# A change to a kernel

A Trainium2 kernel in raw Bass. Each change is traced through the code before it is run; then its result is given, and at the end why.

## The inputs

From the reference program:

~~~python
kernel_name = 'mk_adaln_d2_jaxref_r4_ce3a7d'
~~~

The reference program's inputs, by name, type and shape:

~~~text
L0_attn_x: float32 [8, 1024, 256]
L0_attn_Wq: float32 [256, 256]
L0_attn_bq: float32 [256]
L0_attn_Wk: float32 [256, 256]
L0_attn_bk: float32 [256]
L0_attn_Wv: float32 [256, 256]
L0_attn_bv: float32 [256]
L0_attn_Wo: float32 [256, 256]
L0_attn_bo: float32 [256]
L0_attn_Wpk: float32 [256, 256]
L0_attn_bpk: float32 [256]
L0_attn_Wpq: float32 [256, 256]
L0_attn_bpq: float32 [256]
L0_attn_rel_emb: float32 [256, 256]
L0_ffn_w_gate: float32 [704, 256]
L0_ffn_w_up: float32 [704, 256]
L0_ffn_w_down: float32 [256, 704]
L0_c: float32 [8, 256]
L0_wmod: float32 [256, 1536]
L1_attn_in_proj_w: float32 [2, 1024, 256]
L1_attn_conv_w: float32 [2, 512, 4]
L1_attn_conv_b: float32 [2, 512]
L1_attn_x_proj_w: float32 [2, 48, 512]
L1_attn_dt_proj_w: float32 [2, 512, 16]
L1_attn_dt_proj_b: float32 [2, 512]
L1_attn_A_log: float32 [2, 512, 16]
L1_attn_Dskip: float32 [2, 512]
L1_attn_out_proj_w: float32 [2, 256, 512]
L1_attn_ln_w: float32 [2, 256]
L1_attn_ln_b: float32 [2, 256]
L1_ffn_w_gate: float32 [704, 256]
L1_ffn_w_up: float32 [704, 256]
L1_ffn_w_down: float32 [256, 704]
L1_c: float32 [8, 256]
L1_wmod: float32 [256, 1536]
~~~

## The kernel

This version passes the check below. Parts that the changes do not touch are left out, as marked.

~~~python
import math
import concourse.bass as bass
from concourse import mybir
from contextlib import ExitStack
FP32 = mybir.dt.float32
BF16 = mybir.dt.bfloat16
U32 = mybir.dt.uint32
ALU = mybir.AluOpType
ACT = mybir.ActivationFunctionType
AX = mybir.AxisListType
P = 128
D = 256
DC = D // P
HEADS = 16
DK = D // HEADS
SPAN = 128
INNER = 2 * D
IC = INNER // P
STATE = 16
TAPS = 4
RANK = DK
LAYERS = 2
FFN = 704
FC = -(-FFN // P)
BLOCK = 16
# ... lines 26 to 28 left out
MAGIC_STEP = 0.75 * 2.0 ** 22
BANK = 512
def ge(eng, sem, value):
    if not (isinstance(value, int) and value <= 0):
        eng.wait_ge(sem, value)
class Tile:
# ... lines 35 to 39 left out
    def plus(self, k):
        return Tile(self.j + (self.u + k) // 2, (self.u + k) % 2)
class Steps:
    def __init__(self, eng, sem, base=0):
        self.eng, self.sem, self.base, self.n = eng, sem, base, 0
# ... lines 45 to 56 left out
    for step, src, out, tmp, amax, scale, inv, rows, width in jobs:
        step.issued(v.tensor_reduce(amax, blocks(src), axis=AX.X, op=ALU.max, apply_absolute_value=True))
    for step, src, out, tmp, amax, scale, inv, rows, width in jobs:
        step.wait()
        step.issued(v.tensor_scalar(scale, amax, 1.0 / 6.0, 1e-12, ALU.mult, ALU.max))
    for step, src, out, tmp, amax, scale, inv, rows, width in jobs:
        step.wait()
        step.issued(v.tensor_scalar(amax, scale, 1.0 + 2.0 ** -22, None, ALU.mult))
    for step, src, out, tmp, amax, scale, inv, rows, width in jobs:
        step.wait()
        step.issued(v.reciprocal(inv, amax))
    for step, src, out, tmp, amax, scale, inv, rows, width in jobs:
# ... lines 69 to 71 left out
    for step, src, out, tmp, amax, scale, inv, rows, width in jobs:
        step.wait()
        step.issued(v.tensor_scalar(tmp.bitcast(U32), out.bitcast(U32), 0x7F800000, None, ALU.bitwise_and))
    for step, src, out, tmp, amax, scale, inv, rows, width in jobs:
        step.wait()
        step.issued(v.tensor_scalar(tmp, tmp, 1.0, 1.5 * 2.0 ** 22, ALU.max, ALU.mult))
    for step, src, out, tmp, amax, scale, inv, rows, width in jobs:
        step.wait()
        step.issued(v.tensor_tensor(out, out, tmp, ALU.add))
    for step, src, out, tmp, amax, scale, inv, rows, width in jobs:
# ... lines 82 to 104 left out
def turn_weights(nc, name, ident, jobs):
    with ExitStack() as ctx:
# ... lines 107 to 111 left out
        scale = ctx.enter_context(nc.sbuf_tensor(f"{name}_scale", [P, wide // BLOCK], FP32))
        inv = ctx.enter_context(nc.sbuf_tensor(f"{name}_inv", [P, wide // BLOCK], FP32))
        turned = ctx.enter_context(nc.psum_tensor(f"{name}_turned", [P, 2, 2 * BANK], FP32))
# ... lines 115 to 128 left out
        def _(dve):
            step = Steps(dve, chain)
            for k, (src, how, _) in enumerate(jobs):
# ... lines 132 to 135 left out
                if how == "fp4":
# ... lines 137 to 140 left out
                    last = fp4_scale(nc.vector, o, scale[0:r, 0:nb], r, w)
                elif how is None:
                    last = nc.vector.tensor_copy(o, a)
                else:
                    last = nc.vector.tensor_scalar(o, a, how, None, ALU.mult)
                last.then_inc(ready, 1)
        @block.tensor
        def _(pe):
            for k, (src, _, dests) in enumerate(jobs):
# ... lines 150 to 152 left out
                for c in range(len(dests)):
                    cw = min(P, w - c * P)
                    last = nc.tensor.transpose(turned[0:cw, k % 2, c * P:c * P + r],
# ... lines 156 to 158 left out
        def _(act):
            for k, (src, _, dests) in enumerate(jobs):
                r, w = src.shape
                act.wait_ge(flipped, k + 1)
                for c, dest in enumerate(dests):
                    cw = min(P, w - c * P)
                    last = nc.scalar.activation(dest, turned[0:cw, k % 2, c * P:c * P + r], ACT.Copy)
                last.then_inc(kept, 1)
def modulation_phase(nc, name, cond, w_mod, ident, mods, columns):
# ... lines 168 to 170 left out
    with ExitStack() as ctx:
        def sb(n, shape, dt=FP32):
            return ctx.enter_context(nc.sbuf_tensor(f"{name}_{n}", shape, dt))
        def sem(n):
            sems.append(ctx.enter_context(nc.semaphore(f"{name}_{n}")))
            return sems[-1]
# ... lines 177 to 184 left out
        mod_ps = ctx.enter_context(nc.psum_tensor(f"{name}_mod_ps", [batches, W], FP32))
# ... lines 186 to 231 left out
        def _(dve):
            dve.wait_ge(s_mod, 1)
            step = Steps(dve, s_chain)
            for a in range(2):
                shift, scale, gate = (mod_ps[:, (3 * a + k) * D:(3 * a + k + 1) * D] for k in range(3))
# ... lines 237 to 242 left out
                last = nc.vector.tensor_tensor(row[:, a, 2, :], size[:, :], sign[:, :], ALU.mult)
# ... lines 244 to 252 left out
VW = 32
# ... lines 254 to 264 left out
def position_tables(nc, relT, relT_back, w_pk, w_pq, b_pk, b_pq, scale, split_dram,
                    key_ext, query_ext, key_edge, query_edge, head_mask, table_dram):
    sems = []
    with ExitStack() as ctx:
        def sb(n, shape, dt=FP32):
            return ctx.enter_context(nc.sbuf_tensor(f"pos_{n}", shape, dt))
        def sem(n):
            sems.append(ctx.enter_context(nc.semaphore(f"pos_{n}")))
            return sems[-1]
        rel = sb("rel", [P, 2, DC, EXT])
        w = sb("w", [P, 2, DC, D])
        bias = sb("bias", [P, 2, DC])
# ... lines 277 to 321 left out
        def _(act):
# ... lines 323 to 325 left out
            for k in range(2):
                for f in range(DC):
                    ge(act, s_mm, k * DC + f + 1)
                    nc.scalar.activation(full[:, k, f, :], ps[:, k, f, :], ACT.Identity,
                                         bias=bias[:, k, f:f + 1], scale=scale if k else 1.0).then_inc(s_full, 1)
# ... lines 331 to 342 left out
        def _(dve):
            step = Steps(dve, s_chain)
            ge(dve, s_mask, 3)
            for k, edge, ends in ((0, key_edge, (0, EXT - 2)), (1, query_edge, (EXT - 2, 0))):
                for f in range(DC):
# ... lines 348 to 351 left out
                    for j, (to, width, first) in enumerate(DIFFERENCES[k]):
                        at = ends[j if k == 0 else 1 - j]
# ... lines 354 to 360 left out
def attention_stage(nc, x, columns, wqT, wkT, wvT, bq, bk, bv, scale, ident, key_edge, query_edge,
# ... lines 362 to 367 left out
    with ExitStack() as ctx:
        def sb(n, shape, dt=FP32):
            return ctx.enter_context(nc.sbuf_tensor(f"st_{n}", shape, dt))
        def pb(n, shape, dt=FP32):
            return ctx.enter_context(nc.psum_tensor(f"st_{n}", shape, dt))
        def sem(n):
            sems.append(ctx.enter_context(nc.semaphore(f"st_{n}")))
            return sems[-1]
        w = sb("w", [P, 3, DC, D])
        bias = sb("bias", [P, 2, DC])
# ... lines 378 to 477 left out
        def _(dve):
            ge(dve, s_w, 16 * 6)
            ge(dve, s_vpad, 2)
            def batch(b):
# ... lines 482 to 502 left out
                for side in range(2):
                    for f in range(DC):
                        for g in range(NH):
                            k = (side * DC + f) * NH + g
                            cols = slice(g * BANK, (g + 1) * BANK)
# ... lines 508 to 512 left out
                    for g in range(NH):
                        cols = slice(g * BANK, (g + 1) * BANK)
# ... lines 515 to 570 left out
        def _(act):
# ... lines 572 to 574 left out
            def batch(b):
# ... lines 576 to 585 left out
                for side in range(2):
                    for f in range(DC):
                        for g in range(NH):
                            k = (side * DC + f) * NH + g
                            ge(act, s_qk, b * NPROJ + k + 1)
                            nc.scalar.activation(full[:, side, f, g * BANK:(g + 1) * BANK], qk_ps[:, k % 2, :],
                                                 ACT.Identity, bias=bias[:, side, f:f + 1],
                                                 scale=1.0 if side else scale).then_inc(s_full, 1)
# ... lines 594 to 601 left out
def attention_loop(nc, ident, key_ext, query_ext, q_st, kl_st, kr_st, v_st, table_dram, ctx_dram, heads, T):
# ... lines 603 to 608 left out
    GROUP = BANK // P
# ... lines 610 to 612 left out
    SUM = BANK - GROUP * VW
    sems = []
    with ExitStack() as ctx:
        def sb(n, shape, dt=FP32):
            return ctx.enter_context(nc.sbuf_tensor(f"at_{n}", shape, dt))
        def pb(n, shape, dt=FP32):
            return ctx.enter_context(nc.psum_tensor(f"at_{n}", shape, dt))
        def sem(n):
            sems.append(ctx.enter_context(nc.semaphore(f"at_{n}")))
            return sems[-1]
# ... lines 623 to 654 left out
        def _(sp):
# ... lines 656 to 667 left out
            def load_skew(n1, u1, part):
                a, z = PARTS[part]
                ge(sp, s_tw[part], n1 * (16 * (z - a)) + 16 * (z - a))
                for side, a1, z1, first, to, width in (
                        (0, a, z, 3 * P, P, 2 * P), (1, a, z, P - 1, 0, 2 * P),
                        (0, max(a, 1), z, P, 0, P), (1, a, min(z, TT - 1), 4 * P - 1, 2 * P, P)):
                    sp.dma_start(skew[:, u1, side, a1:z1, to:to + width],
                                 skewed(u1, side, a1, z1, first, width)).then_inc(s_sk[part], 16)
# ... lines 676 to 826 left out
        def _(act):
# ... lines 828 to 832 left out
            def exps(m1, i):
                ge(act, s_max, m1 + 1)
                ge(act, s_T, m1 * 2 - 2)
                nc.scalar.activation(probs[:, i % 2, :], s_ps[:, i % 2, :], ACT.Exp, bias=nmax[:, i % 2:i % 2 + 1],
                                     scale=1.0).then_inc(s_exp, 1)
# ... lines 838 to 868 left out
        def _(dve):
            def maxima(m1, i, u):
# ... lines 871 to 875 left out
                nc.vector.tensor_tensor(near, near, skew[:, u, 0, i, c0:c0 + (hi - lo) * P], ALU.add).then_inc(s_add, 1)
# ... lines 877 to 885 left out
            def normalise(group, n0, u0, more=1):
# ... lines 887 to 889 left out
                summed = c_ps[:, SUM:SUM + GROUP * VW].rearrange("p (t d) -> p t d", d=VW)
                nc.vector.reciprocal(share[:, :], summed[:, :, DK]).then_inc(s_share, 1)
                ge(dve, s_share, done + 1)
                o = out[:, u0, group * GROUP * DK:(group + 1) * GROUP * DK].rearrange("p (t d) -> p t d", d=DK)
                nc.vector.tensor_tensor(o, summed[:, :, 0:DK], share[:, :].unsqueeze(2).to_broadcast([P, GROUP, DK]),
                                        ALU.mult).then_inc(s_out, 1)
            lanes = ident[:, :].rearrange("p (a d) -> p d a", d=VW)
            nc.vector.tensor_reduce(pick[:, :], lanes, axis=AX.X, op=ALU.add).then_inc(s_pick, 1)
# ... lines 898 to 916 left out
def attention_output(nc, x_in, x_out, mods, ctx_dram, woT, bo, ident, batches):
# ... lines 918 to 920 left out
    with ExitStack() as ctx:
        def sb(n, shape, dt=FP32):
            return ctx.enter_context(nc.sbuf_tensor(f"ao_{n}", shape, dt))
        def sem(n):
            sems.append(ctx.enter_context(nc.semaphore(f"ao_{n}")))
            return sems[-1]
# ... lines 927 to 938 left out
        s_o, s_b, s_g, s_y, s_st = sem("product"), sem("biased"), sem("gated"), sem("y"), sem("stored")
# ... lines 940 to 965 left out
        def _(dve):
            ge(dve, s_w, 16 * (2 + batches))
            def batch(b):
# ... lines 969 to 974 left out
                for t in range(TT):
                    ge(dve, s_o, b * TT + t + 1)
                    nc.vector.tensor_tensor(res[:, t % 2, :], o_ps[:, t % 2, 0:D], bo_row[:, :], ALU.add).then_inc(s_b, 1)
                    ge(dve, s_b, b * TT + t + 1)
                    nc.vector.tensor_tensor(res[:, t % 2, :], res[:, t % 2, :],
                                            gate[:, bass.ds(b, 1), :].rearrange("p a d -> p (a d)"), ALU.mult).then_inc(s_g, 1)
                    ge(dve, s_g, b * TT + t + 1)
                    nc.vector.tensor_tensor(yt[:, t, :], res[:, t % 2, :], xt[:, t, :], ALU.add).then_inc(s_y, 1)
# ... lines 983 to 1022 left out
def attention_phase(nc, x_in, x_out, mods, columns, a, ident, batches):
# ... lines 1024 to 1026 left out
    scale = 1.0 / math.sqrt(DK * 3)
# ... lines 1028 to 1034 left out
    with ExitStack() as ctx:
        def sb(n, shape, dt=FP32):
            return ctx.enter_context(nc.sbuf_tensor(f"att_{n}", shape, dt))
# ... lines 1038 to 1048 left out
def ffn_phase(nc, name, x_in, x_out, mods, w_gate, w_up, w_down, ident, batches):
# ... lines 1050 to 1054 left out
    with ExitStack() as ctx:
        def sb(n, shape, dt=FP32):
            return ctx.enter_context(nc.sbuf_tensor(f"{name}_{n}", shape, dt))
        def pb(n, shape, dt=FP32):
            return ctx.enter_context(nc.psum_tensor(f"{name}_{n}", shape, dt))
        def sem(n):
            sems.append(ctx.enter_context(nc.semaphore(f"{name}_{n}")))
            return sems[-1]
# ... lines 1063 to 1169 left out
        def _(pool):
# ... lines 1171 to 1175 left out
            def body(t, early, ahead, norm, turn, middle, hturn, last):
# ... lines 1177 to 1180 left out
                if ahead:
                    k, u = t3.n, t3.u
                    pool.wait_ge(s_centered, k + 1)
                    pool.tensor_tensor(xn[:, u, :], xn[:, u, :], mod_row(t3, 0), ALU.mult).then_inc(s_scaled, 1)
                if norm:
                    pool.tensor_scalar(xscale[:, :], xamax[:, t2.u, :], 1.0 / 6.0, 1e-12, ALU.mult, ALU.max).then_inc(s_xscale, 1)
                if ahead:
                    k, u = t3.n, t3.u
                    pool.wait_ge(s_scaled, k + 1)
                    pool.tensor_tensor(xn[:, u, :], xn[:, u, :], mod_row(t3, 1), ALU.add).then_inc(s_xn, 1)
# ... lines 1191 to 1193 left out
                if last:
# ... lines 1195 to 1197 left out
                    pool.tensor_tensor(res[:, u, :], res[:, u, :], xr[:, u, :], ALU.add).then_inc(s_res, 1)
                if middle:
                    pool.tensor_scalar(hscale[:, :], hamax[:, t.u, :], 1.0 / 6.0, 1e-12, ALU.mult, ALU.max).then_inc(s_hscale, 1)
                if early:
# ... lines 1202 to 1204 left out
                    pool.tensor_tensor(rstd[:, 0:1], mean_var[:, 1:2], eps[:, :], ALU.add).then_inc(s_vareps, 1)
# ... lines 1206 to 1209 left out
                    pool.tensor_tensor(shift[:, :], shift[:, :], rstd[:, 1:2], ALU.mult).then_inc(s_shift, 1)
# ... lines 1211 to 1222 left out
        def _(dve):
# ... lines 1224 to 1227 left out
            def body(t, early, ahead, norm, turn, middle, hturn, last):
# ... lines 1229 to 1236 left out
                if middle:
# ... lines 1238 to 1242 left out
                    v.tensor_tensor(h[:, :].rearrange("p (a w) -> p a w", a=2),
                                    gate[:, u, :].rearrange("p (a w) -> p a w", a=2),
                                    gu_ps[:, 2:4, 0:HALF], ALU.mult).then_inc(s_h, 1)
# ... lines 1246 to 1287 left out
                if last:
# ... lines 1289 to 1291 left out
                    v.tensor_tensor(res[:, u, :], out_ps[:, 0:D], mod_row(t0, 2), ALU.mult).then_inc(s_gated, 1)
# ... lines 1293 to 1304 left out
        def _(pe):
            def body(t, early, ahead, norm, turn, middle, hturn, last):
# ... lines 1307 to 1335 left out
                if turn:
# ... lines 1337 to 1340 left out
                    for w, at in ((wg, 0), (wu, 2)):
# ... lines 1342 to 1346 left out
                        mm.then_inc(s_gate if at == 0 else s_gu, 1)
            run(pe, body)
        @block.scalar
        def _(act):
            act.wait_ge(s_magic, 1)
            def body(t, early, ahead, norm, turn, middle, hturn, last):
# ... lines 1353 to 1358 left out
                if ahead:
# ... lines 1360 to 1363 left out
                    nc.scalar.activation(xn[:, u, :], x[:, u, :], ACT.Identity, bias=shift[:, :],
                                         scale=rstd[:, 1:2]).then_inc(s_centered, 1)
                if norm:
                    act.wait_ge(s_xchain, t.plus(2).n * QSTEPS + AT_MASK)
                    nc.scalar.activation(xtmp[:, :], xtmp[:, :], ACT.Identity, bias=magic[:, :],
                                         scale=MAGIC_STEP).then_inc(s_xstep, 1)
# ... lines 1370 to 1379 left out
                if middle:
                    act.wait_ge(s_hchain, t.n * QSTEPS + AT_MASK)
                    nc.scalar.activation(htmp[:, :], htmp[:, :], ACT.Identity, bias=magic[:, :],
                                         scale=MAGIC_STEP).then_inc(s_hstep, 1)
                if turn:
                    t1 = t.plus(1)
# ... lines 1386 to 1391 left out
SLOTS = IC * STATE
# ... lines 1393 to 1395 left out
AT_OUT, AT_OUT_ACT = (11, 13, 16, 18), (17, 19, 22, 24)
AT_DTK, AT_DTK_ACT = (52, 2, 15, 32), (56, 8, 21, 38)
AT_DTK_DVE, AT_DTK_POOL = (58, 11, 23, 40), (59, 12, 24, 41)
AT_Z, AT_Z_ACT = (40, 43, 54, 56), (46, 49, 60, 62)
# ... lines 1400 to 1417 stand in the diff
        super().__init__(j, u)
        self.n_static = n_static
    def plus(self, k):
        t = super().plus(k)
        return Item(t.j, t.u, None if self.n_static is None else self.n_static + k)
def first_body(k):
    return k.n_static == -1
def mamba_weights(nc, name, w, layer, ident, wx, diag, skip, wz, xpT, dtT, outT, cols, a_neg):
    sems = []
    with ExitStack() as ctx:
        taps = ctx.enter_context(nc.sbuf_tensor(f"{name}_taps", [P, IC, TAPS], FP32))
        a_exp = ctx.enter_context(nc.sbuf_tensor(f"{name}_a_exp", [P, IC, STATE], FP32))
# ... lines 1430 to 1435 left out
        def _(sp):
# ... lines 1437 to 1443 left out
            sp.dma_start(cols[:, :, :], w["cols"][layer]).then_inc(loaded, 16)
# ... lines 1445 to 1447 left out
        def _(act):
            act.wait_ge(loaded, 16 * 8)
            nc.scalar.activation(a_exp[:, :, :], a_exp[:, :, :], ACT.Exp).then_inc(exp_done, 1)
        @block.vector
        def _(dve):
# ... lines 1453 to 1458 left out
            nc.vector.tensor_scalar(a_neg[:, :, :], a_exp[:, :, :], -1.0, None, ALU.mult).then_inc(made, 1)
            dve.wait_ge(made, 1)
def mamba_layer(nc, name, layer, x_src, x_base, x_dst, mods, w, ident, batches):
    T = x_src.shape[0] // batches
    assert T == 2 * BANK
    items = 2 * batches
    QT = BANK // P
    first, last = layer == 0, layer == LAYERS - 1
    bc_dram = nc.dram_tensor(f"{name}_bc_rows", (2, 2 * STATE, BANK), FP32, kind="Internal").ap()
    with ExitStack() as ctx:
        def sb(n, shape, dt=FP32):
            return ctx.enter_context(nc.sbuf_tensor(f"{name}_{n}", shape, dt))
        def pb(n, shape, dt=FP32):
            return ctx.enter_context(nc.psum_tensor(f"{name}_{n}", shape, dt))
        sems = []
        def sem(n):
            sems.append(ctx.enter_context(nc.semaphore(f"{name}_{n}")))
            return sems[-1]
# ... lines 1477 to 1483 left out
        cols = sb("cols", [P, 3, IC])
        a_neg = sb("a_neg", [P, IC, STATE])
        mamba_weights(nc, f"{name}_w", w, layer, ident, wx, diag, skip, wz, xpT, dtT, outT, cols, a_neg)
        nrow = 2 if first else 1
# ... lines 1488 to 1499 left out
        one, minus_one = sb("one", [P, 1]), sb("minus_one", [P, 1])
        zeros = sb("zeros", [P, TAPS - 1])
        xT = sb("xT", [P, DC, BANK])
        xc = sb("xc", [P, 2, BANK + TAPS - 1])
        edge = sb("edge", [P, IC, TAPS - 1])
# ... lines 1505 to 1525 stand in the diff
        s_const, s_set, s_mod = sem("const_loaded"), sem("const_set"), sem("mod_loaded")
        s_src, s_xres = sem("src_loaded"), sem("xres_loaded")
        s_hchain, s_hrs, s_hrow, s_xin = (sem(n) for n in ("hchain", "h_rstd", "h_rows", "xin_kept"))
        s_T, s_Tc, s_xc, s_xcc = sem("x_turned"), sem("x_turned_kept"), sem("xc"), sem("xc_kept")
        s_cv, s_cvc, s_u = sem("conv"), sem("conv_kept"), sem("u_done")
        s_xd, s_xdc, s_bcs = sem("xdbl"), sem("xdbl_kept"), sem("bc_stored")
        s_bc = [sem(f"bc_loaded{q}") for q in range(4)]
        s_dp, s_dpc, s_achain, s_ln, s_vchain, s_dt, s_dtu = (sem(n) for n in (
            "dtproj", "dtproj_read", "act_chain", "log_done", "log_added", "dt_done", "dtu_done"))
# ... lines 1535 to 1541 stand in the diff
        s_res, s_st = sem("res"), sem("stored")
        HSTEPS = 3
        OSTEPS = 4 if not last else 6
        s_rows = s_hrow if first else s_src
        rows = QT // 2
        RING = [("T", 0, 1), ("T", 1, 1), ("dt", 1, 0), ("xc", 0, 1), ("xc", 1, 1), ("conv", 0, 1), ("out", 0, -1),
# ... lines 1548 to 1550 left out
        PER = {"dt": (s_dpc, IC), "out": (s_oc, QT), "z": (s_zc, IC), "T": (s_Tc, 2), "xc": (s_xcc, IC), "conv": (s_cvc, IC),
               "xd": (s_xdc, 1)}
        def ring_bank(kind, i, k, rel):
            at = RING.index((kind, i, rel))
            return (at + len(RING) * k.u) % 2
        def ring_free(pe, kind, i, k, rel, head, scan, tail):
            here = {1: head, 0: scan, -1: tail}
            at = RING.index((kind, i, rel)) - 2
            while at >= 0 and not here[RING[at][2]]:
                at -= 2
            if at >= 0:
                kd, idx, r = RING[at]
                item = k.plus(r)
            else:
                if first_body(k):
                    return
                at += len(RING)
                if k.n_static is not None and k.n_static == items:
                    while RING[at][2] == 1:
                        at -= 2
                kd, idx, r = RING[at]
                item = k.plus(r - 1)
            s, per = PER[kd]
            ge(pe, s, item.n * per + idx + 1)
        def state(s1):
# ... lines 1576 to 1581 stand in the diff
            body(Item(0, 0, 0), True, True, True, False)
            if items > 2:
                body(Item(0, 1, 1), True, True, True, True)
                body(Item(1, 0, 2), True, True, True, True)
            if items > 4:
                with eng.Fori(1, items // 2 - 1) as j:
                    body(Item(j, 1), True, True, True, True)
                    body(Item(j + 1, 0), True, True, True, True)
            body(Item(items // 2 - 1, 1, items - 1), False, False, True, True)
            body(Item(items // 2, 0, items), False, False, False, True)
# ... lines 1592 to 1594 left out
        def _(sp):
            for i in range(2):
                sp.dma_start(ln[:, i, :], w["ln"][layer, i:i + 1, :].to_broadcast([P, D])).then_inc(s_const, 16)
            def item_rows(ap, t):
                return ap[bass.ds((t.n % items) * BANK, BANK), :].rearrange("(t p) d -> p t d", p=P)
# ... lines 1600 to 1607 left out
            def body(k, ahead, head, scan, tail):
                if tail:
                    t = k.plus(-1)
                    if last:
# ... lines 1612 to 1615 left out
                if tail:
                    t = k.plus(-1)
                    sp.wait_ge(s_res, t.n + 1)
                    sp.dma_start(item_rows(x_dst, t), o_sb[:, :, :]).then_inc(s_st, 16)
                if ahead:
                    load_rows(k.plus(2))
                if head:
                    t = k.plus(1)
                    sp.wait_ge(s_xdc, t.n + 1)
                    sp.dma_start(bc_dram[t.u], xd[RANK:RANK + 2 * STATE, :]).then_inc(s_bcs, 16)
                    sp.wait_ge(s_bcs, t.n * 16 + 16)
                    for q in range(4):
# ... lines 1628 to 1635 stand in the diff
            run(sp, body)
            sp.wait_ge(s_st, 16 * items)
            sp.wait_ge(s_src, 16 * (items + 1))
            if first:
                sp.wait_ge(s_mod, 16 * (batches + 1))
        @block.gpsimd
        def _(pool):
            pool.memset(half[:, :], -0.5).then_inc(s_set, 1)
            pool.memset(one[:, :], 1.0).then_inc(s_set, 1)
# ... lines 1645 to 1649 left out
            def norm_scale(t, side, done):
                at = t.n * 2
                pool.tensor_tensor(rstd[:, side, 0, :], mv[:, side, :, 1], eps[:, :], ALU.add).then_inc(s_norm[side], 1)
                pool.tensor_tensor(shift[:, side, :], mv[:, side, :, 0], minus[:, :], ALU.mult)
                pool.wait_ge(s_norm[side], at + 1)
                pool.tensor_tensor(rstd[:, side, 1, :], rstd[:, side, 0, :], half[:, :], ALU.pow).then_inc(s_norm[side], 1)
                pool.wait_ge(s_norm[side], at + 2)
                pool.tensor_tensor(shift[:, side, :], shift[:, side, :], rstd[:, side, 1, :], ALU.mult).then_inc(done, 1)
            def body(k, ahead, head, scan, tail):
                for s in range(SLOTS):
                    c, n = divmod(s, STATE)
                    if scan:
                        if n == 0:
                            pool.wait_ge(s_dtu, k.n * IC + c + 1)
                        if c == 0 and n % 4 == 0:
                            pool.wait_ge(s_bc[n // 4], k.n * 32 + 32)
                        ge(pool, s_scan, k.n * SLOTS + s - RINGS + 1)
                        pool.tensor_tensor(bx[:, s % RINGS, :], dtu[:, c, :], bc[:, 0, n, :], ALU.mult).then_inc(s_bx, 1)
# ... lines 1668 to 1688 stand in the diff
                        if scan and s - i in AT_DTK_POOL[1:]:
                            step(k, AT_DTK_POOL.index(s - i))
                        if head and s - i == AT_DTK_POOL[0]:
                            step(k.plus(1), 0)
                    if tail and s == AT_ONORM + 3:
                        t = k.plus(-1)
                        pool.wait_ge(s_ochain, t.n * OSTEPS + 2)
                        norm_scale(t, 1, s_ors)
                    if tail and s == (AT_RES_LAST if last else AT_RES):
                        t = k.plus(-1)
                        if first:
                            pool.wait_ge(s_xin, t.n + 1)
                        pool.wait_ge(s_ochain, (t.n + 1) * OSTEPS)
                        pool.tensor_tensor(o_sb[:, :, :], o_sb[:, :, :], xin[:, t.u if first else 1, :, :],
                                           ALU.add).then_inc(s_res, 1)
                    if ahead and first and s == AT_LN + 3:
                        t = k.plus(2)
# ... lines 1706 to 1709 left out
        def _(dve):
            dve.wait_ge(s_const, 16 * 2)
            def times_c(k, s):
                t, s1 = (k, s - 1) if s > 0 else (k.plus(-1), SLOTS - 1)
                c, n = divmod(s1, STATE)
                m = t.n * SLOTS + s1
                dve.wait_ge(s_scan, m + 1)
# ... lines 1717 to 1727 stand in the diff
                for i in range(QT):
                    ins = nc.vector.bn_stats(stats[:, side, i, :], x[:, i, :])
                return ins
            def norm_aggr(side):
                nc.vector.memset(spare[:, :], 0.0)
                for i in range(QT):
                    ins = nc.vector.bn_aggr(mv[:, side, i, :], stats[:, side, i, :])
                return ins
            def mod_row(i):
# ... lines 1737 to 1743 stand in the diff
                    c, n = divmod(s, STATE)
                    m = k.n * SLOTS + s
                    if scan:
                        dve.wait_ge(s_dA, m + 1)
                        if s in TIMES_C_POOL:
                            ge(dve, s_gp, k.n * TC_POOL + slots_before(s, True) - 1)
# ... lines 1750 to 1756 stand in the diff
                        if s > 0 and c == 0 and (n - 1) % 4 == 0:
                            dve.wait_ge(s_bc[(n - 1) // 4], k.n * 32 + 32)
                        times_c(k, s)
                    if tail and s == AT_Y[3]:
                        combine(b, IC - 1)
                    if scan and s in AT_DTK_DVE[1:]:
                        softplus_sum(k, AT_DTK_DVE.index(s))
                    if scan and s in AT_Y[:3]:
                        combine(k, AT_Y.index(s))
                    if tail:
# ... lines 1767 to 1773 left out
                        if s == AT_OSCALE:
                            dve.wait_ge(s_ocen, b.n * 2 + 2)
                            nc.vector.tensor_tensor(o_sb[:, :, :], o_sb[:, :, :],
                                                    ln[:, 0:1, :].to_broadcast([P, QT, D]), ALU.mult).then_inc(s_ochain, 1)
                        if s == AT_OSCALE + 1:
                            dve.wait_ge(s_ochain, done + 3)
                            nc.vector.tensor_tensor(o_sb[:, :, :], o_sb[:, :, :],
                                                    ln[:, 1:2, :].to_broadcast([P, QT, D]), ALU.add).then_inc(s_ochain, 1)
                        if last and s == AT_OSCALE + 2:
                            dve.wait_ge(s_ochain, done + 4)
                            dve.wait_ge(s_xres, b.n * 48 + 48)
                            nc.vector.tensor_tensor(o_sb[:, :, :], o_sb[:, :, :], xin[:, 0, :, :],
                                                    ALU.add).then_inc(s_ochain, 1)
                        if last and s == AT_OSCALE + 3:
                            dve.wait_ge(s_ochain, done + 5)
                            nc.vector.tensor_tensor(o_sb[:, :, :], o_sb[:, :, :], mod_row(0), ALU.mult).then_inc(s_ochain, 1)
                    if ahead and first:
# ... lines 1791 to 1797 left out
                        if s == AT_HSCALE:
                            dve.wait_ge(s_hcen, a2.n * 2 + 2)
                            dve.wait_ge(s_mod, a2.j * 16 + 16)
                            nc.vector.tensor_tensor(src[:, :, :], src[:, :, :], mod_row(0), ALU.mult).then_inc(s_hchain, 1)
                        if s == AT_HSCALE + 1:
                            dve.wait_ge(s_hchain, done + 3)
                            nc.vector.tensor_tensor(src[:, :, :], src[:, :, :], mod_row(1), ALU.add).then_inc(s_hrow, 1)
# ... lines 1805 to 1808 left out
        def _(pe):
            def body(k, ahead, head, scan, tail):
# ... lines 1811 to 1833 left out
                for s in range(SLOTS):
# ... lines 1835 to 1852 left out
                    if head and s in AT_T:
                        i = AT_T.index(s)
                        if i == 0:
                            pe.wait_ge(s_rows, (a.n + 1) if first else (a.n * 16 + 16))
                        ring_free(pe, "T", i, k, 1, *flags)
                        for f in range(DC):
                            for r in range(rows):
                                mm = nc.tensor.transpose(
                                    ring[:, ring_bank("T", i, k, 1), (f * rows + r) * P:(f * rows + r + 1) * P],
                                    src[:, i * rows + r, f * P:(f + 1) * P], ident[:, :])
# ... lines 1863 to 1868 left out
                    if head and s == AT_XDBL:
                        pe.wait_ge(s_u, a.n + 1)
                        ring_free(pe, "xd", 0, k, 1, *flags)
                        for c in range(IC):
                            mm = nc.tensor.matmul(ring[0:RANK + 2 * STATE, ring_bank("xd", 0, k, 1), :], xpT[:, c, :],
# ... lines 1874 to 1876 left out
                        dt_proj(a, 0, 1)
                    if s > 0 and scan or s == 0 and tail:
                        t, s1 = (k, s - 1) if s > 0 else (b, SLOTS - 1)
                        c, n = divmod(s1, STATE)
# ... lines 1881 to 1892 stand in the diff
            nc.scalar.preload_act_table_set(EXP_LN)
            act.wait_ge(s_set, 6)
            def body(k, ahead, head, scan, tail):
                b, a = k.plus(-1), k.plus(1)
# ... lines 1897 to 1915 stand in the diff
                                                   scale=rstd[:, side, 1, i:i + 1])
                    return ins
                for s in range(SLOTS):
                    c, n = divmod(s, STATE)
                    if scan:
# ... lines 1921 to 1927 stand in the diff
                    if scan and s - 1 in AT_DTK_ACT[1:]:
                        log_steps(k, AT_DTK_ACT.index(s - 1))
                    if scan and s == AT_SILU_Z:
                        act.wait_ge(s_zc, k.n * IC + IC)
                        nc.scalar.activation(sz[:, k.u, :, :], sz[:, k.u, :, :], ACT.Silu).then_inc(s_sz, 1)
                        nc.scalar.preload_act_table_set(EXP_LN)
                    if tail and s in AT_OUT_ACT:
# ... lines 1935 to 1938 left out
                        nc.scalar.activation(o_sb[:, i, :], ring[:, ring_bank("out", i, k, -1), 0:D],
                                             ACT.Copy).then_inc(s_oc, 1)
                    if head and s in AT_Z_ACT:
# ... lines 1942 to 1945 left out
                        nc.scalar.activation(sz[:, a.u, i, :], ring[:, ring_bank("z", i, k, 1), :], ACT.Copy).then_inc(s_zc, 1)
# ... lines 1947 to 1968 left out
                    if head and s in AT_CONV_ACT:
# ... lines 1970 to 1974 left out
                        nc.scalar.activation(u[:, a.u, i, :], ring[:, ring_bank("conv", i, k, 1), :], ACT.Identity,
                                             bias=cols[:, 0, i:i + 1]).then_inc(s_cvc, 1)
# ... lines 1977 to 1999 left out
def network(nc, a, y, batches):
# ... lines 2001 to 2005 left out
    with ExitStack() as ctx:
        ident = ctx.enter_context(nc.sbuf_tensor("ident", [P, P], FP32))
        make_identity(nc, ident)
        with nc.sbuf_tensor("columns", [P, 2, DC, batches], FP32) as columns:
# ... lines 2010 to 2050 left out
~~~

## The check

Each version is built for the chip and then run in the instruction-level simulator with its race detector on. The run must end, and the outputs must be finite and agree with the reference within bounds. A version can fail by a data race, a semaphore race, a deadlock, NaN or inf, wrong values, a read of memory that it has not written, or a refusal by the build. The simulator fills memory that was never written with NaN and refuses most reads of bytes that still belong to an earlier tile.

## Change 1, to the kernel above

~~~diff
--- before.py
+++ after.py
@@ -1400,18 +1400,37 @@
 AT_U = 45
 AT_SILU_Z = 12
 AT_XDBL, AT_XDBL_ACT = 47, 53
-AT_Y = (29, 38, 54, 4)
+AT_Y = (29, 38, 54, 7)
 AT_ONORM, AT_OCENTER, AT_OSCALE = 26, (33, 34), 44
 AT_RES, AT_RES_LAST = 47, 50
 AT_XIN = 50
 AT_LN, AT_HCENTER, AT_HSCALE = 53, (58, 59), 61
 RINGS = 4
-DA_RING = 2
+DA_RING, DA_PSUM = 4, 2
+G_DVE, G_POOL = 3, 2
 TIMES_C_POOL = tuple(s for s in range(IC * STATE) if s * 18 // (IC * STATE) != (s + 1) * 18 // (IC * STATE))
 POOL_LAG = 3
+SUM_LAG_POOL = 5
 def slots_before(s, pool):
     return sum((i in TIMES_C_POOL) == pool for i in range(s))
 TC_DVE, TC_POOL = slots_before(IC * STATE, False), slots_before(IC * STATE, True)
+def sum_order(s):
+    return (s + (SUM_LAG_POOL if s in TIMES_C_POOL else 1), s in TIMES_C_POOL)
+def sums_to(s, first=False, last=False):
+    at, pool = sum_order(s)
+    n = 0
+    for i in range(IC * STATE):
+        i_at, i_pool = sum_order(i)
+        n += (i_at, i_pool) <= (at, pool)
+        if not first:
+            n -= (i_at - IC * STATE, i_pool) > (at, pool)
+        if not last:
+            n += (i_at + IC * STATE, i_pool) <= (at, pool)
+    return n
+def last_summed(c):
+    return max(range(c * STATE, (c + 1) * STATE), key=sum_order)
+def turned_over(i, ring, count):
+    return i - ring if i >= ring else max(range(i % ring, count, ring)) - count
 EXP_LN = "natural_log_exp_and_others"
 class Item(Tile):
     def __init__(self, j, u, n_static=None):
@@ -1505,21 +1524,20 @@
         u = sb("u", [P, 2, IC, BANK])
         sz = sb("sz", [P, 2, IC, BANK])
         xd = sb("xd", [RANK + 2 * STATE, BANK])
-        v = sb("v", [P, BANK])
-        e = sb("e", [P, BANK])
         p1 = sb("p1", [P, BANK])
         q1 = sb("q1", [P, BANK])
-        lnp = sb("lnp", [P, BANK])
         dt = sb("dt", [P, IC, BANK])
         dtu = sb("dtu", [P, IC, BANK])
         bc = sb("bc", [P, 2, STATE, BANK])
         bx = sb("bx", [P, RINGS, BANK])
-        g = sb("g", [P, RINGS, BANK])
+        g_dve = sb("g_dve", [P, G_DVE, BANK])
+        g_pool = sb("g_pool", [P, G_POOL, BANK])
+        dA_sb = sb("dA_sb", [P, DA_RING - DA_PSUM, BANK])
         carry = sb("carry", [P, SLOTS])
         yz = sb("yz", [P, IC, BANK])
         o_sb = sb("o_sb", [P, QT, D])
         hs_sb = sb("hs_sb", [P, 2, BANK])
-        dA = pb("dA", [P, DA_RING, BANK])
+        dA = pb("dA", [P, DA_PSUM, BANK])
         hs = pb("hs", [P, 2, BANK])
         y_ps = pb("y_ps", [P, 2, BANK])
         ring = pb("ring", [P, 2, BANK])
@@ -1535,7 +1553,7 @@
         s_norm = [sem("h_norm"), sem("o_norm")]
         s_hcen, s_ocen = sem("h_centered"), sem("o_centered")
         s_dA, s_bx, s_scan, s_g, s_y = (sem(n) for n in ("dA", "bx", "scan", "g", "y"))
-        s_gp = sem("g_pool")
+        s_gp = sem("g_from_pool")
         s_z, s_zc, s_sz = sem("z"), sem("z_kept"), sem("sz_done")
         s_yz, s_rest = sem("y_gated"), sem("rest_done")
         s_o, s_oc, s_ochain, s_ors = (sem(n) for n in ("out", "out_kept", "ochain", "o_rstd"))
@@ -1576,6 +1594,18 @@
             if s1 in TIMES_C_POOL:
                 return hs_sb[:, slots_before(s1, True) % 2, :]
             return hs[:, slots_before(s1, False) % 2, :]
+        def decay(s):
+            i = s % DA_RING
+            return dA[:, i, :] if i < DA_PSUM else dA_sb[:, i - DA_PSUM, :]
+        by_dve = [s for s in range(SLOTS) if s not in TIMES_C_POOL]
+        by_pool = [s for s in range(SLOTS) if s in TIMES_C_POOL]
+        def summed(t, s):
+            return t.n * SLOTS + sums_to(s, t.n_static == 0, t.n_static == items - 1)
+        def product_read(eng, t, slots, i, ring):
+            i = turned_over(i, ring, len(slots))
+            if i >= 0 or t.n_static != 0:
+                t = t if i >= 0 else t.plus(-1)
+                ge(eng, s_y, summed(t, slots[i]))
         def run(eng, body):
             body(Item(-1, 0, -2), True, False, False, False)
             body(Item(-1, 1, -1), True, True, False, False)
@@ -1628,8 +1658,10 @@
                         n = q * 4
                         if not first_body(k):
                             sp.wait_ge(s_bx, k.n * SLOTS + (IC - 1) * STATE + n + 4)
-                            sp.wait_ge(s_y, k.n * SLOTS + (IC - 1) * STATE + n + 4)
                         for i in range(2):
+                            if i == 1 and not first_body(k):
+                                at = (IC - 1) * STATE + n
+                                sp.wait_ge(s_y, summed(k, max(range(at, at + 4), key=sum_order)))
                             rows_of = bc_dram[t.u, i * STATE + n:i * STATE + n + 4, :].rearrange("n t -> (n t)")
                             sp.dma_start(bc[:, i, n:n + 4, :], rows_of.unsqueeze(0).to_broadcast([P, 4 * BANK])
                                          ).then_inc(s_bc[q], 16)
@@ -1668,21 +1700,19 @@
                     if s >= POOL_LAG and scan or s < POOL_LAG and tail:
                         t, s1 = (k, s - POOL_LAG) if s >= POOL_LAG else (k.plus(-1), SLOTS + s - POOL_LAG)
                         if s1 in TIMES_C_POOL:
-                            m1 = t.n * SLOTS + s1
-                            pool.wait_ge(s_scan, m1 + 1)
-                            ge(pool, s_y, m1 - RINGS + 1)
-                            pool.tensor_tensor(g[:, s1 % RINGS, :], state(s1), bc[:, 1, s1 % STATE, :],
+                            p = slots_before(s1, True)
+                            pool.wait_ge(s_scan, t.n * SLOTS + s1 + 1)
+                            product_read(pool, t, by_pool, p, G_POOL)
+                            pool.tensor_tensor(g_pool[:, p % G_POOL, :], state(s1), bc[:, 1, s1 % STATE, :],
                                                ALU.mult).then_inc(s_gp, 1)
                     def rest(t, c):
                         pool.wait_ge(s_ln, t.n * IC + c + 1)
-                        pool.tensor_tensor(e[:, :], q1[:, :], e[:, :], ALU.subtract).then_inc(s_rest, 1)
+                        pool.tensor_tensor(dtu[:, c, :], q1[:, :], dtu[:, c, :], ALU.subtract).then_inc(s_rest, 1)
                     def make_dt(t, c):
-                        ge(pool, s_dA, (t.n - 1) * SLOTS + (c + 1) * STATE)
                         pool.wait_ge(s_rest, t.n * IC + c + 1)
                         pool.wait_ge(s_vchain, t.n * IC + c + 1)
-                        pool.tensor_tensor(dt[:, c, :], v[:, :], e[:, :], ALU.subtract).then_inc(s_dt, 1)
+                        pool.tensor_tensor(dt[:, c, :], dt[:, c, :], dtu[:, c, :], ALU.subtract).then_inc(s_dt, 1)
                     def make_dtu(t, c):
-                        ge(pool, s_bx, (t.n - 1) * SLOTS + (c + 1) * STATE)
                         pool.wait_ge(s_dt, t.n * IC + c + 1)
                         pool.tensor_tensor(dtu[:, c, :], dt[:, c, :], u[:, t.u, c, :], ALU.mult).then_inc(s_dtu, 1)
                     for i, step in enumerate((rest, make_dt, make_dtu)):
@@ -1717,11 +1747,12 @@
                 if t.u == 0:
                     nc.vector.tensor_copy(carry[:, s1:s1 + 1], state(s1)[:, BANK - 1:BANK])
                 if s1 not in TIMES_C_POOL:
-                    ge(dve, s_y, m - RINGS + 1)
-                    nc.vector.tensor_tensor(g[:, s1 % RINGS, :], state(s1), bc[:, 1, n, :], ALU.mult).then_inc(s_g, 1)
+                    d = slots_before(s1, False)
+                    product_read(dve, t, by_dve, d, G_DVE)
+                    nc.vector.tensor_tensor(g_dve[:, d % G_DVE, :], state(s1), bc[:, 1, n, :], ALU.mult).then_inc(s_g, 1)
             def combine(t, c):
                 dve.wait_ge(s_sz, t.n + 1)
-                dve.wait_ge(s_y, t.n * SLOTS + (c + 1) * STATE)
+                dve.wait_ge(s_y, summed(t, last_summed(c)))
                 ge(dve, s_o, t.n * QT)
                 nc.vector.tensor_tensor(yz[:, c, :], y_ps[:, c % 2, :], sz[:, t.u, c, :], ALU.mult).then_inc(s_yz, 1)
             def norm_stats(x, side):
@@ -1737,7 +1768,7 @@
                 return mod[:, i:i + 1, :].to_broadcast([P, QT, D])
             def softplus_sum(t, c):
                 dve.wait_ge(s_ln, t.n * IC + c + 1)
-                nc.vector.scalar_tensor_tensor(v[:, :], v[:, :], 0.0, lnp[:, :], ALU.max, ALU.add).then_inc(s_vchain, 1)
+                nc.vector.scalar_tensor_tensor(dt[:, c, :], dt[:, c, :], 0.0, p1[:, :], ALU.max, ALU.add).then_inc(s_vchain, 1)
             def body(k, ahead, head, scan, tail):
                 b, a, a2 = k.plus(-1), k.plus(1), k.plus(2)
                 for s in range(SLOTS):
@@ -1750,7 +1781,7 @@
                         else:
                             ge(dve, s_g, k.n * TC_DVE + slots_before(s, False) - 1)
                         dve.wait_ge(s_bx, m + 1)
-                        nc.vector.tensor_tensor_scan(state(s), dA[:, s % DA_RING, :], bx[:, s % RINGS, :],
+                        nc.vector.tensor_tensor_scan(state(s), decay(s), bx[:, s % RINGS, :],
                                                      initial=carry[:, s:s + 1] if k.u else 0.0,
                                                      op0=ALU.mult, op1=ALU.add).then_inc(s_scan, 1)
                     if s > 0 and scan or s == 0 and tail:
@@ -1881,12 +1912,19 @@
                         if n == 0:
                             ge(pe, s_yz, t.n * IC + c - 1)
                             nc.tensor.matmul(y_ps[:, c % 2, :], skip[:, c, :], u[:, t.u, c, :], start=True, stop=False)
+                        if s1 not in TIMES_C_POOL:
+                            d = slots_before(s1, False)
+                            pe.wait_ge(s_g, t.n * TC_DVE + d + 1)
+                            nc.tensor.matmul(y_ps[:, c % 2, :], ident[:, :], g_dve[:, d % G_DVE, :],
+                                             start=False, stop=(s1 == last_summed(c))).then_inc(s_y, 1)
+                    if s >= SUM_LAG_POOL and scan or s < SUM_LAG_POOL and tail:
+                        lag = s - SUM_LAG_POOL
+                        t, s1 = (k, lag) if lag >= 0 else (b, SLOTS + lag)
                         if s1 in TIMES_C_POOL:
-                            pe.wait_ge(s_gp, t.n * TC_POOL + slots_before(s1 + 1, True))
-                        else:
-                            pe.wait_ge(s_g, t.n * TC_DVE + slots_before(s1 + 1, False))
-                        nc.tensor.matmul(y_ps[:, c % 2, :], ident[:, :], g[:, s1 % RINGS, :],
-                                         start=False, stop=(n == STATE - 1)).then_inc(s_y, 1)
+                            c, p = s1 // STATE, slots_before(s1, True)
+                            pe.wait_ge(s_gp, t.n * TC_POOL + p + 1)
+                            nc.tensor.matmul(y_ps[:, c % 2, :], ident[:, :], g_pool[:, p % G_POOL, :],
+                                             start=False, stop=(s1 == last_summed(c))).then_inc(s_y, 1)
             run(pe, body)
         @block.scalar
         def _(act):
@@ -1897,19 +1935,22 @@
                 def exp_steps(t, c, rel):
                     m = t.n * IC + c
                     act.wait_ge(s_dp, m + 1)
-                    ge(act, s_dt, m)
+                    ge(act, s_dA, (t.n - 1) * SLOTS + (c + 1) * STATE)
+                    ge(act, s_bx, (t.n - 1) * SLOTS + (c + 1) * STATE)
                     src_ps = ring[:, ring_bank("dt", c, k, rel), :]
-                    nc.scalar.activation(v[:, :], src_ps, ACT.Identity, bias=cols[:, 1, c:c + 1])
-                    nc.scalar.activation(e[:, :], src_ps, ACT.Abs, bias=cols[:, 1, c:c + 1]).then_inc(s_dpc, 1)
+                    nc.scalar.activation(dt[:, c, :], src_ps, ACT.Identity, bias=cols[:, 1, c:c + 1])
+                    nc.scalar.activation(dtu[:, c, :], src_ps, ACT.Abs, bias=cols[:, 1, c:c + 1]).then_inc(s_dpc, 1)
                     act.wait_ge(s_dpc, m + 1)
-                    nc.scalar.activation(e[:, :], e[:, :], ACT.Exp, scale=-1.0).then_inc(s_achain, 1)
+                    nc.scalar.activation(dtu[:, c, :], dtu[:, c, :], ACT.Exp, scale=-1.0).then_inc(s_achain, 1)
                 def log_steps(t, c):
                     m = t.n * IC + c
                     act.wait_ge(s_achain, m * 2 + 1)
-                    nc.scalar.activation(p1[:, :], e[:, :], ACT.Identity, bias=one[:, :]).then_inc(s_achain, 1)
+                    ge(act, s_vchain, m)
+                    ge(act, s_rest, m)
+                    nc.scalar.activation(p1[:, :], dtu[:, c, :], ACT.Identity, bias=one[:, :]).then_inc(s_achain, 1)
                     act.wait_ge(s_achain, m * 2 + 2)
                     nc.scalar.activation(q1[:, :], p1[:, :], ACT.Identity, bias=minus_one[:, :])
-                    nc.scalar.activation(lnp[:, :], p1[:, :], ACT.Ln).then_inc(s_ln, 1)
+                    nc.scalar.activation(p1[:, :], p1[:, :], ACT.Ln).then_inc(s_ln, 1)
                 def center(x, side, half):
                     for i in range(half * rows, half * rows + rows):
                         ins = nc.scalar.activation(x[:, i, :], x[:, i, :], ACT.Identity, bias=shift[:, side, i:i + 1],
@@ -1921,7 +1962,7 @@
                         if n == 0:
                             act.wait_ge(s_dt, k.n * IC + c + 1)
                         ge(act, s_scan, k.n * SLOTS + s - DA_RING + 1)
-                        nc.scalar.activation(dA[:, s % DA_RING, :], dt[:, c, :], ACT.Exp,
+                        nc.scalar.activation(decay(s), dt[:, c, :], ACT.Exp,
                                              scale=a_neg[:, c, n:n + 1]).then_inc(s_dA, 1)
                     if scan and s in AT_DTK_ACT[1:]:
                         exp_steps(k, AT_DTK_ACT.index(s), 0)
~~~

### Trace

1. Hunks in order.
 - Constants: AT_Y[3] goes 4→7; DA_RING 2→4 with DA_PSUM=2; G_DVE=3, G_POOL=2, SUM_LAG_POOL=5; the helpers `sum_order`, `sums_to`, `last_summed`, `turned_over` are new.
 - Buffers: v, e, lnp, g leave; g_dve, g_pool, dA_sb arrive; PSUM dA keeps 2 banks.
 - s_gp gets a new name string. `decay`, `summed`, `product_read` are new.
 - SP: the s_y wait moves before the i==1 DMA only.
 - Pool: products go to g_pool; dt/dtu are used in place of v/e; two waits leave.
 - DVE: products go to g_dve; combine, softplus_sum and the scan operand change.
 - PE: pool sums lag by 5.
 - ACT: exp_steps and log_steps work in dt, dtu, p1; dA uses `decay`.

2. Space. Removed per partition: v, e, lnp at 2048 B each plus g at 8192 B, 14336 B. Added: 6144 + 4096 + 4096 = 14336 B. The growth is zero. PSUM stays dA 2 + hs 2 + y_ps 2 + ring 2 = 8 banks.

3. Slots. SLOTS=64; `s * 18 // 64` changes at 3,7,10,14,17,21,24,28,31,35,39,42,46,49,53,56,60,63, so 18 go to the pool and 46 to DVE. The first three DVE slots are 0,1,2; the last is 62.

4. Does `sums_to` match PE's order? PE at step s issues the DVE sum of s-1, then the pool sum of s-5; `sum_order` gives (s+1, False) and (s+5, True). Check slot 14: key (19, True). Own DVE slots 0..18 without 3,7,10,14,17 give 14; pool slots 3,7,10,14 give 4; total 18. PE at step 19 has done exactly those. Slot 63: key (68, True), so all 64 own sums plus the next item's slots 0,1,2, giving 67; slot 3 falls at 72. PE in the next body at step 4 has issued DVE sums 0..2 (step 4's s1=3 is a pool slot), so 67 holds. For the last item `last` removes the three. In the Fori, k and b lie between items 2 and items-2, so None for n_static is right. The Trainium skill states that MATMULs complete in program order, so the count names definite sums.

5. y_ps accumulation. Keys of the last sums: c0 slot 14 at 19, c1 slot 31 at 36, c2 slot 46 at 51, c3 slot 63 at 68 (next step 4). Starts are at 1, 17, 33, 49. Bank 0: c0 ends at 19, c2 starts at 33; c2 ends at 51, the next c0 starts at 65. Bank 1: c1 ends at 36, c3 starts at 49; c3 ends at 68, the next c1 starts at 81. Two groups are never open in one bank. Each start still waits `ge(pe, s_yz, t.n * IC + c - 1)`, so DVE's read is over before the clear. combine sits at 29, 38, 54 and 7, each after its last key; with the old value 4, slot 63 would have been tight, hence 7.

6. g rings. `turned_over(d, 3, 46)` for d=0,1,2 gives 45-46=-1, 43-46=-3, 44-46=-2. Index 45%3=0, 43%3=1, 44%3=2, so each names the real last user of that buffer. d=3 gives 0. Pool: 18%2=0, p=0 gives -2 (slot 60), p=1 gives -1 (slot 63). Item 0 skips only the negative ones. PE waits `t.n * TC_DVE + d + 1` and `t.n * TC_POOL + p + 1`, the exact producers.

7. Can the new waits lock? The pool product of slot 7 at pool step 10 waits for prev slot 63, PE step 4, needing DVE products 0..2, whose bx and scans come earlier. Mid-item: slot 24 (step 27) waits for the sum of 17, PE step 22, needing DVE product 20 (21 goes to the pool), reached with bx 21. DVE product 20 waits three DVE slots back, slot 16, PE step 17, needing the pool sum of 10 and nothing later. No cycle shows among these. PE's other waits in left-out lines cannot be checked.

8. SP. q=3 waits s_y for slot 63 of k, which includes item t's slots 0..2. Is that circular? Those need bc q=0, both halves of which were issued before; q=1, 2 wait keys 58 and 61 (slots 53, 56). It closes. B half: s_bx at 48+n+4 ends all its pool reads. Could the earlier i=0 increment disturb an s_bc waiter for k? bx of the group's last slot waits for a scan four slots back, in the fourth column block, so DVE has passed its c==0 wait. C half: the largest sum key of the four implies all four products are done, since PE is in order.

9. dA ring. Slot s waits for `s - DA_RING + 1` scans, so slot s-4 is read. `decay` sends residues 0,1 to PSUM banks and 2,3 to dA_sb, and the scan reads by the same function. tensor_tensor_scan now has either one PSUM input or two SBUF inputs starting at partition 0, which the VectorE rules allow.

10. Removed waits. `ge(act, s_dt, m)` guarded single v and e; they are now per chunk. make_dt's s_dA and make_dtu's s_bx waits moved to exp_steps, ahead of the new first writers: `(t.n - 1) * SLOTS + (c + 1) * STATE`. For c=0 at step 56 of k the values are k.n*64+16, long past. For item 0 they are non-positive and skipped.

11. softplus chain. Abs→dtu is followed by `act.wait_ge(s_dpc, m + 1)` before Exp. p1 reads dtu after `m * 2 + 1`. rest overwrites dtu after s_ln, so log's read is over. make_dt waits s_rest and s_vchain; make_dtu overwrites dtu after s_dt. ACT dA waits s_dt.

12. p1 and q1 are single. Previous p1 reader: softplus_sum, closed by `ge(act, s_vchain, m)`. Previous q1 reader: rest, closed by `ge(act, s_rest, m)`. Do those lock? ACT logs chunks at 57, 9, 22, 39; DVE sums at 58, 11, 23, 40; pool at 59, 12, 24, 41; each previous chunk comes first.

13. In-place Ln on p1 just after q1 reads p1: no wait between. It is a write after a read on one engine; Ln also follows the s_achain wait for its own input. The stale read the Trainium skill reports is a read after a write, which this is not. Ln's increment comes after both instructions for rest and softplus_sum.

14. Names: the printed uses of v, e, lnp and g in the scan layer are all replaced; left-out lines cannot be seen.

15. Weighing: no fault was found. The riskiest access is the in-place use of dt, dtu and p1 across ACT, DVE and Pool; the s_vchain, s_rest, s_dA and s_bx waits in exp_steps and log_steps close it. Next riskiest is the reordered s_y count, which steps 4 and 6 match to PE's order. The forecast is a pass.

Verdict before the run: it passes the check (chance of passing: 85 in 100).

### Result

The version passed the check. It also gave the right result on a Trainium2 chip.

## Why change 1 passed

A near version failed with a data race:

~~~text
RaceCondition: Single-core race (core 0)
WRITE(mb0_g_dve) without proper synchronization with prior op READ(mb0_g_dve) which is PE instruction #27339, but this WRITE is only synchronized with PE instructions through #27329.
Prior Instruction I-12970 :  PE Matmult wait:S[mb0_g]>=1 out=[dt.float32@mb0_y_ps_set:[[1024, 128], [1, 512]]] in=[dt.float32@mb0_g_dve_set:[[1536, 128], [1, 512]], dt.float32@ident_set:[[128, 128], [1, 128]]] start_tensor_calc=False stop_tensor_calc=False tile_size=(128, 128) tile_position=(0, 0)  update:S[mb0_y]++1
[cut]
~~~

From that version to this one (the hunks that bear on the fault; 2 others are left out):

~~~diff
--- before.py
+++ after.py
@@ -1417,7 +1417,15 @@
 def sum_order(s):
     return (s + (SUM_LAG_POOL if s in TIMES_C_POOL else 1), s in TIMES_C_POOL)
-def sums_to(s):
-    own = sum(sum_order(i) <= sum_order(s) for i in range(IC * STATE))
-    return own - sum((at - IC * STATE, pool) > sum_order(s) for at, pool in map(sum_order, range(IC * STATE)))
+def sums_to(s, first=False, last=False):
+    at, pool = sum_order(s)
+    n = 0
+    for i in range(IC * STATE):
+        i_at, i_pool = sum_order(i)
+        n += (i_at, i_pool) <= (at, pool)
+        if not first:
+            n -= (i_at - IC * STATE, i_pool) > (at, pool)
+        if not last:
+            n += (i_at + IC * STATE, i_pool) <= (at, pool)
+    return n
 def last_summed(c):
     return max(range(c * STATE, (c + 1) * STATE), key=sum_order)
@@ -1592,7 +1600,11 @@
         by_dve = [s for s in range(SLOTS) if s not in TIMES_C_POOL]
         by_pool = [s for s in range(SLOTS) if s in TIMES_C_POOL]
-        def product_read(eng, n, slots, i, ring):
+        def summed(t, s):
+            return t.n * SLOTS + sums_to(s, t.n_static == 0, t.n_static == items - 1)
+        def product_read(eng, t, slots, i, ring):
             i = turned_over(i, ring, len(slots))
-            ge(eng, s_y, (n if i >= 0 else n - 1) * SLOTS + sums_to(slots[i]))
+            if i >= 0 or t.n_static != 0:
+                t = t if i >= 0 else t.plus(-1)
+                ge(eng, s_y, summed(t, slots[i]))
         def run(eng, body):
             body(Item(-1, 0, -2), True, False, False, False)
@@ -1737,9 +1749,9 @@
                 if s1 not in TIMES_C_POOL:
                     d = slots_before(s1, False)
-                    product_read(dve, t.n, by_dve, d, G_DVE)
+                    product_read(dve, t, by_dve, d, G_DVE)
                     nc.vector.tensor_tensor(g_dve[:, d % G_DVE, :], state(s1), bc[:, 1, n, :], ALU.mult).then_inc(s_g, 1)
             def combine(t, c):
                 dve.wait_ge(s_sz, t.n + 1)
-                dve.wait_ge(s_y, t.n * SLOTS + sums_to(last_summed(c)))
+                dve.wait_ge(s_y, summed(t, last_summed(c)))
                 ge(dve, s_o, t.n * QT)
                 nc.vector.tensor_tensor(yz[:, c, :], y_ps[:, c % 2, :], sz[:, t.u, c, :], ALU.mult).then_inc(s_yz, 1)
~~~

The easiest break is the count that stands for "this slot's sum has been read". PE issues DVE sums one step late and pool sums five steps late, so items overlap. Slots 60 and 63 of an item are summed at keys 65 and 68, inside the next item.

`sums_to` subtracts those late sums only under `if not first:` and adds the next item's early ones only under `if not last:`. `summed` passes the flags from `t.n_static`.

The near version subtracts always. In item 0 no earlier item exists. Slot 0, key (1, False), gets 1 - 2 = -1 where 1 is right, so `ge` skips the wait. Slot 4 (d=3) then overwrites the `g_dve` buffer of slot 0 unordered. The message fits: the PE read waits `S[mb0_g]>=1`, the first product of `mb0`. The writer is not named; slot 4's product is the likely one. Slots 1 and 2 also come out one short (1 for 2, 2 for 3).

The near version also lacks the addition: slot 63 counts 64 instead of 67, so `combine` of the last column block could read `y_ps` early. No run shows that.

The deciding rule is in the code: a semaphore wait protects a buffer only if its value counts that buffer's reader, or an instruction whose completion implies that the reader is done. The simulator's message confirms it.

The trace in hindsight. The forecast was right. Steps 4 and 6 decided it: 18 for slot 14, 67 for slot 63, and the ring predecessors -1, -3, -2 and -2, -1 recount correctly. They did not work an early slot of item 0, where `first` matters and where the near version broke; slot 0 gives 1 there, but -1 in later items.

Step 8 is false in "in the fourth column block": for q=0 the last slot is 51, its wait is for 48 scans, and that ends at slot 47, in the third block. The conclusion stands, since slot 47 is also past c==0.

Step 5's reason for 7 is a guess. Step 7 left PE's hidden waits open and step 14 the hidden uses of old names; the pass settles both for the simulator, and the chip run gave the right result.

To carry over. When a change makes one engine's increments interleave work of neighbouring items, recount each wait value for the first slots of the first item and the last slots of a middle and the last item, since a missing neighbour shifts the count.
